# A change to a kernel

A Trainium2 kernel in raw Bass. Each change is traced through the code before it is run; then its result is given, and at the end why.

## The inputs

From the reference program:

~~~python
kernel_name = 'mk_xattn_seq_d2_seqx_r2_8bbab0'
~~~

The reference program's inputs, by name, type and shape:

~~~text
x: float32 [2, 2048, 512]
ctx_1024: float32 [2, 77, 512]
L0_xattn_Wq: float32 [512, 512]
L0_xattn_bq: float32 [512]
L0_xattn_Wk: float32 [512, 512]
L0_xattn_bk: float32 [512]
L0_xattn_Wv: float32 [512, 512]
L0_xattn_bv: float32 [512]
L0_xattn_W1: float32 [2048, 512]
L0_xattn_b1: float32 [2048]
L0_xattn_W2: float32 [512, 2048]
L0_xattn_b2: float32 [512]
L0_xattn_ln_g: float32 [512]
L0_xattn_ln_b: float32 [512]
L1_xattn_ln1_g: float32 [512]
L1_xattn_ln1_b: float32 [512]
L1_xattn_attn_qkv_w: float32 [1536, 512]
L1_xattn_attn_qkv_b: float32 [1536]
L1_xattn_attn_proj_w: float32 [512, 512]
L1_xattn_attn_proj_b: float32 [512]
L1_xattn_ln2_g: float32 [512]
L1_xattn_ln2_b: float32 [512]
L1_xattn_q_w: float32 [512, 512]
L1_xattn_q_b: float32 [512]
L1_xattn_k_w: float32 [512, 512]
L1_xattn_k_b: float32 [512]
L1_xattn_v_w: float32 [512, 512]
L1_xattn_v_b: float32 [512]
L1_xattn_ca_proj_w: float32 [512, 512]
L1_xattn_ca_proj_b: float32 [512]
L1_xattn_ln3_g: float32 [512]
L1_xattn_ln3_b: float32 [512]
L1_xattn_fc_w: float32 [2048, 512]
L1_xattn_fc_b: float32 [2048]
L1_xattn_proj_w: float32 [512, 2048]
L1_xattn_proj_b: float32 [512]
~~~

## The kernel

This version passes the check below. Parts that the changes do not touch are left out, as marked.

~~~python
from contextlib import ExitStack
import concourse.bass as bass
from concourse import mybir
F32 = mybir.dt.float32
F32R = mybir.dt.float32r
BF16 = mybir.dt.bfloat16
ALU = mybir.AluOpType
ACT = mybir.ActivationFunctionType
AX_X = mybir.AxisListType.X
P = 128
B, S, D = 2, 2048, 512
H = 16
DH = D // H
SK = 77
DFF = 2048
TOK = B * S
KT = D // P
G = D // P
HG = H // G
CH = 512
NCH = TOK // CH
TT = CH // P
FT = DFF // P
CPB = S // CH
KEYS = HG * SK
SCALE = float(DH) ** -0.5
EPS = 1e-5
MASKED = -1e30
BANK = 512
# ... lines 30 to 41 stand in the diff
    return not (isinstance(n, int) and n == count - 1)
def raw32(ap):
    return ap.bitcast(F32)
def mm3(pe, out, w_hi, w_lo, x_hi, x_lo, start, stop):
    pe.matmul(out, w_hi, x_hi, start=start, stop=False)
    pe.matmul(out, w_hi, x_lo, start=False, stop=False)
    return pe.matmul(out, w_lo, x_hi, start=False, stop=stop)
class Stage:
    def __init__(self, nc, tag, ctx):
        self.nc, self.tag, self.ctx, self.sems = nc, tag, ctx, []
    def sb(self, name, shape, dt=F32):
        return self.ctx.enter_context(self.nc.sbuf_tensor(f"{self.tag}_{name}", shape, dt))
    def psum(self, name, shape):
        return self.ctx.enter_context(self.nc.psum_tensor(f"{self.tag}_{name}", shape, F32))
    def sem(self, name):
        s = self.nc.alloc_semaphore(f"{self.tag}_{name}")
        self.sems.append(s)
        return s
    def close(self):
        self.nc.clear_and_free_semaphores(self.sems)
        self.nc.all_engine_barrier()
def build_constants(nc, ctx, c):
    def sb(name, shape, dt=F32):
        return ctx.enter_context(nc.sbuf_tensor(name, shape, dt))
    c["ident"] = sb("ident", [P, P])
    c["ident_bf"] = sb("ident_bf", [P, P], BF16)
    c["half_neg"] = sb("half_neg", [P, TT])
    c["eps"] = sb("eps", [P, TT])
    with ExitStack() as own:
        st = Stage(nc, "const", own)
        made = st.sem("made")
        with nc.Block() as block:
            @block.gpsimd
            def _(pool):
                pool.memset(c["ident"][:, :], 0.0).then_inc(made, 1)
                pool.wait_ge(made, 1)
                pool.affine_select(out=c["ident"][:, :], in_=c["ident"][:, :], compare_op=ALU.not_equal,
                                   fill=1.0, base=0, pattern=[[-1, P]], channel_multiplier=1).then_inc(made, 1)
                pool.wait_ge(made, 2)
                pool.tensor_copy(c["ident_bf"][:, :], c["ident"][:, :]).then_inc(made, 1)
# ... lines 82 to 84 left out
        st.close()
class LnTail:
    def __init__(self, st, c, gain, shift, out_t):
        self.c, self.gain, self.shift, self.out_t = c, gain, shift, out_t
# ... lines 89 to 95 left out
        self.psum = st.psum("ln_psum", [P, 2, BANK])
# ... lines 97 to 101 left out
        self.turned = st.sem("turned")
# ... lines 103 to 111 left out
    def pool_rstd(self, pool, n):
# ... lines 113 to 115 left out
        pool.tensor_tensor(self.veps[:, :, :], self.mv[:, :, 1:2], self.c["eps"][:, :].unsqueeze(2),
                           ALU.add).then_inc(self.veps_made, 1)
# ... lines 118 to 120 left out
    def dve_z(self, dve, y, n):
        wait(dve, self.rstd_made, n + 1)
        if not_first(n):
            wait(dve, self.turned, n * KT)
        for t in range(TT):
            dve.tensor_scalar(self.z[:, t, :], y[:, t, :], self.mv[:, t, 0:1], self.rstd[:, t:t + 1],
                              ALU.subtract, ALU.mult).then_inc(self.z_made, 1)
    def pe_turn(self, pe, n):
        wait(pe, self.z_made, n * TT + TT)
        for ft in range(KT):
            wait(pe, self.evacuated, n * KT + ft + 1)
            for t in range(TT):
                last = pe.transpose(self.psum[:, ft % 2, t * P:(t + 1) * P],
                                    self.z[:, t, ft * P:(ft + 1) * P], self.c["ident"][:, :])
            last.then_inc(self.turned, 1)
    def act_credit(self, act):
        act.sem_inc(self.evacuated, 2)
    def act_out(self, act, n):
        for ft in range(KT):
            wait(act, self.turned, n * KT + ft + 1)
            wait(act, self.stored[ft % 2], (n * 2 + ft // 2 + 1) * 16)
            act.activation(self.out[:, ft % 2, :], self.psum[:, ft % 2, :], ACT.Identity,
                           bias=self.shift[:, ft:ft + 1],
                           scale=self.gain[:, ft:ft + 1]).then_inc(self.evacuated, 1)
    def sp_credit(self, sp):
        for s in self.stored:
            sp.sem_inc(s, 16)
    def sp_store(self, sp, n):
        for ft in range(KT):
            wait(sp, self.evacuated, n * KT + ft + 3)
            sp.dma_start(self.out_t[:, ft, bass.ds(n * CH, CH)],
                         self.out[:, ft % 2, :]).then_inc(self.stored[ft % 2], 16)
    def sp_drain(self, sp):
        for s in self.stored:
            sp.wait_ge(s, NCH * 2 * 16 + 16)
class SplitInput:
    def __init__(self, st, src, slots, slot_free, name="x"):
        self.src, self.slots = src, slots
        self.slot_free = slot_free
        self.raw = st.sb(f"{name}_raw", [P, 2, CH])
        self.hi = st.sb(f"{name}_hi", [P, slots, KT, CH], F32R)
        self.lo = st.sb(f"{name}_lo", [P, slots, KT, CH], F32R)
        self.loaded = [st.sem(f"{name}_loaded{i}") for i in range(2)]
        self.hi_made = st.sem(f"{name}_hi_made")
        self.lo_made = st.sem(f"{name}_lo_made")
    def sp_load(self, sp, n):
        for kt in range(KT):
# ... lines 168 to 182 stand in the diff
                              ALU.subtract).then_inc(self.lo_made, 1)
    def make_both(self, eng, n, u):
        self.slot_free(eng, n)
        for kt in range(KT):
            wait(eng, self.loaded[kt % 2], (n * 2 + kt // 2 + 1) * 16)
            eng.tensor_copy(self.hi[:, u % self.slots, kt, :],
                            self.raw[:, kt % 2, :]).then_inc(self.hi_made, 1)
            wait(eng, self.hi_made, n * KT + kt + 1)
            eng.tensor_tensor(self.lo[:, u % self.slots, kt, :], self.raw[:, kt % 2, :],
                              raw32(self.hi[:, u % self.slots, kt, :]),
                              ALU.subtract).then_inc(self.lo_made, 1)
    def pe_ready(self, pe, n):
        wait(pe, self.lo_made, n * KT + KT + 2)
    def halves(self, u, kt, cols):
        u = u % self.slots
        return self.hi[:, u, kt, cols], self.lo[:, u, kt, cols]
class Weights:
    PIECE = 512
    def __init__(self, st, pieces, name="w"):
# ... lines 202 to 206 left out
        self.loaded = [st.sem(f"{name}_loaded{i}") for i in range(2)]
        self.hi_made = st.sem(f"{name}_hi_made")
        self.lo_made = st.sem(f"{name}_lo_made")
    def sp_load(self, sp, first=0, last=None):
        for k in range(first, len(self.pieces) if last is None else last):
            wait(sp, self.lo_made, k - 1)
            sp.dma_start(self.raw[:, k % 2, :], self.pieces[k]).then_inc(self.loaded[k % 2], 16)
    def make_hi(self, eng, copy):
        for k in range(len(self.pieces)):
            eng.wait_ge(self.loaded[k % 2], (k // 2 + 1) * 16)
            copy(self.hi[:, k, :], self.raw[:, k % 2, :]).then_inc(self.hi_made, 1)
    def make_lo(self, eng):
        for k in range(len(self.pieces)):
            eng.wait_ge(self.hi_made, k + 1)
            eng.tensor_tensor(self.lo[:, k, :], self.raw[:, k % 2, :], raw32(self.hi[:, k, :]),
                              ALU.subtract).then_inc(self.lo_made, 1)
    def make_both(self, eng):
        for k in range(len(self.pieces)):
            eng.wait_ge(self.loaded[k % 2], (k // 2 + 1) * 16)
            eng.tensor_copy(self.hi[:, k, :], self.raw[:, k % 2, :]).then_inc(self.hi_made, 1)
            eng.wait_ge(self.hi_made, k + 1)
            eng.tensor_tensor(self.lo[:, k, :], self.raw[:, k % 2, :], raw32(self.hi[:, k, :]),
                              ALU.subtract).then_inc(self.lo_made, 1)
    def halves(self, k, cols=slice(0, 512)):
        return self.hi[:, k, cols], self.lo[:, k, cols]
def load_columns(nc, ctx, d, c):
    cols = ctx.enter_context(nc.sbuf_tensor("vector_columns", [P, d["columns"].shape[1]], F32))
    c["cols"] = cols
    with ExitStack() as own:
        st = Stage(nc, "cols", own)
        loaded = st.sem("loaded")
        with nc.Block() as block:
            @block.sync
            def _(sp):
                sp.dma_start(cols[:, :], d["columns"]).then_inc(loaded, 16)
                sp.wait_ge(loaded, 16)
        st.close()
def stage_ff(nc, tag, c, x_t, residual, w1, w2, b1, b2_row, y_out, norm=None):
    with ExitStack() as ctx:
        st = Stage(nc, tag, ctx)
# ... lines 247 to 261 left out
        hi_done = st.sem("hi_done")
        lo_done = st.sem("lo_done")
# ... lines 264 to 266 left out
        with nc.Block() as block:
            @block.sync
            def _(sp):
# ... lines 270 to 280 left out
                def body(n, u, use):
                    if ln and not_first(n):
                        ln.sp_store(sp, n - 1)
                    if not_last(n):
                        load_residual(n + 1, 1 - u, use + u)
                        x.sp_load(sp, n + 1)
                    wait(sp, y_done, n * TT + TT)
                    sp.dma_start(y_out[:, bass.ds(n * TT, TT), :], y[:, u]).then_inc(y_stored[u], 16)
# ... lines 289 to 295 left out
            def _(pool):
                w.make_both(pool)
                pool.wait_ge(b2_loaded, 16)
                def body(n, u, use):
                    wait(pool, res_loaded[u], (use + 1) * 16)
                    pool.tensor_tensor(y[:, u], y[:, u], b2[:, :].unsqueeze(1).to_broadcast([P, TT, D]),
                                       ALU.add).then_inc(res_biased, 1)
                    if ln and not_first(n):
                        ln.pool_rstd(pool, n - 1)
                over_chunks(pool, body)
                if ln:
                    ln.pool_rstd(pool, NCH - 1)
# ... lines 308 to 311 left out
                def body(n, u, use):
                    for j in range(FT):
                        wait(act, up_done, n * FT + j + 1)
                        wait(act, lo_done, n * FT + j - 1)
                        act.activation(act_out[:, j % 2, :], up[:, j % 2, :], ACT.Gelu,
                                       bias=b1[:, j:j + 1]).then_inc(gelu_done, 1)
                        if ln and j == 8 and not_first(n):
                            ln.act_out(act, n - 1)
# ... lines 320 to 372 left out
                def body(n, u, use):
                    for j in range(FT):
                        up_tile(n, j)
                        if ln and j == 8 and not_first(n):
                            ln.pe_turn(pe, n - 1)
                        if j >= 2:
                            down_tile(n, j - 2)
                    down_tile(n, FT - 2)
                    down_tile(n, FT - 1)
# ... lines 382 to 387 left out
        st = Stage(nc, tag, ctx)
        summed = st.sem("summed")
# ... lines 390 to 402 left out
            att = st.sb("att", [P, 2, KT, CH])
# ... lines 404 to 407 left out
            shifted = st.sem("shifted")
# ... lines 409 to 486 left out
                def body(n, u, use):
                    if w is not None and not_last(n):
                        x.make_hi(act, act.copy, n + 1, 1 - u)
                    if not_first(n):
                        ln.act_out(act, n - 1)
# ... lines 492 to 537 left out
def stage_qkv(nc, tag, c, x_t, w, bias_cols, v_row, qk_out, v_out):
    with ExitStack() as ctx:
        st = Stage(nc, tag, ctx)
# ... lines 541 to 552 left out
        v_done = st.sem("v_done")
        qk_stored = [[st.sem(f"qk_stored{i}{k}") for k in range(4)] for i in range(2)]
        v_stored = st.sem("v_stored")
        with nc.Block() as block:
            @block.sync
            def _(sp):
# ... lines 559 to 576 left out
            def _(pool):
                x.lo_credit(pool)
                x.make_lo(pool, 0, 0)
                def body(n, u, use):
                    if not_last(n):
                        x.make_lo(pool, n + 1, 1 - u)
                over_chunks(pool, body)
            @block.scalar
            def _(act):
                weights.make_hi(act, act.copy)
                x.make_hi(act, act.copy, 0, 0)
                def body(n, u, use):
                    if not_last(n):
                        x.make_hi(act, act.copy, n + 1, 1 - u)
                    for f in range(8):
                        if f % KT == 0:
                            wait(act, qk_stored[u][2 * (f // KT)], use * 16)
                        wait(act, done, 2 * tiles + n * tiles + f + 1)
                        act.activation(hi[:, u, f // KT, f % KT, :], acc[:, f % 4, :], ACT.Identity,
                                       bias=bias_cols[:, f:f + 1]).then_inc(hi_out, 1)
                over_chunks(act, body)
            @block.vector
            def _(dve):
                weights.make_lo(dve)
                dve.wait_ge(row_loaded, 16)
                def body(n, u, use):
                    for f in range(8):
# ... lines 604 to 606 left out
                        dve.scalar_tensor_tensor(out=lo[:, u, f // KT, f % KT, :], in0=acc[:, f % 4, :],
                                                 scalar=bias_cols[:, f:f + 1],
                                                 in1=raw32(hi[:, u, f // KT, f % KT, :]),
                                                 op0=ALU.add, op1=ALU.subtract).then_inc(lo_out, 1)
                    wait(dve, v_stored, n * 16)
                    for t in range(TT):
                        wait(dve, done, 2 * tiles + n * tiles + 8 + t + 1)
                        dve.tensor_tensor(v[:, t, :], acc[:, t, :], row[:, :], ALU.add).then_inc(v_done, 1)
                over_chunks(dve, body)
            @block.tensor
            def _(pe):
                pe.sem_inc(done, 2 * tiles)
                pe.wait_ge(weights.lo_made, len(w))
                def body(n, u, use):
                    x.pe_ready(pe, n)
                    for f in range(8):
                        if f < 4:
                            wait(pe, v_done, (n - 1) * TT + f + 1)
                        else:
                            wait(pe, lo_out, n * 8 + f - 3)
                        for kt in range(KT):
                            cols = slice((f % KT) * P, (f % KT) * P + P)
                            last = mm3(pe, acc[:, f % 4, :], *weights.halves((f // KT) * KT + kt, cols),
                                       *x.halves(u, kt, slice(0, CH)), start=(kt == 0), stop=(kt == KT - 1))
                        last.then_inc(done, 1)
                    for t in range(TT):
                        wait(pe, lo_out, n * 8 + 5 + t)
                        for kt in range(KT):
                            last = mm3(pe, acc[:, t, :], *x.halves(u, kt, slice(t * P, t * P + P)),
                                       *weights.halves(2 * KT + kt), start=(kt == 0), stop=(kt == KT - 1))
                        last.then_inc(done, 1)
# ... lines 638 to 756 stand in the diff
        def steps(body):
            def chunk(n, u, use):
                for t in range(TT):
                    body(n * TT + t, n, t, u, use)
            return chunk
# ... lines 762 to 822 stand in the diff
                                   bias=q_bias[:, g:g + 1]).then_inc(q_hi_done, 1)
# ... lines 824 to 961 stand in the diff
    NW = B * G
    STACK = 3 * DH
    units = [TT * (q + 1) for q in range(NQ)]
    first_unit = [sum(units[:q]) for q in range(NQ)]
    UNITS = sum(units)
    LAG = 5
    items, rows_due = [], []
    for q in range(NQ):
        for h in range(HG):
            for t in range(TT):
                for block_ in range(q + 1):
                    items.append(("scores", q, h, t, block_))
                    if rows_due and len(items) >= rows_due[0][0]:
                        items.append(rows_due.pop(0)[1])
            rows_due.append((len(items) + LAG, ("row", q, h)))
    items += [row for _, row in rows_due]
    ITEMS = len(items)
    row_at = {(it[1], it[2]): i for i, it in enumerate(items) if it[0] == "row"}
    BEFORE = row_at[0, HG - 1] + 1
    STEADY = ITEMS * 2 // 5
    def lot(w, g):
        rest = first_unit[NQ - 1]
        done = {rest - 2: ITEMS - 2, rest: ITEMS, UNITS: ITEMS + STEADY}
        if not_first(w):
            done[0] = STEADY
        else:
            done[0] = BEFORE
            for q in range(1, NQ - 1):
                done[first_unit[q]] = row_at[q, HG - 1] + 1
        marks = sorted(done)
        def by(unit):
            at = max(m for m in marks if m <= unit)
            if at == UNITS:
                return done[UNITS]
            to = min(m for m in marks if m > unit)
            return done[at] + (done[to] - done[at]) * (unit - at) // (to - at)
        for q in range(1, NQ):
            assert by(first_unit[q]) > row_at[q, HG - 1]
        span = range(by(g), by(g + 1))
        return [i for i in span if i < ITEMS or not_last(w, NW)]
# ... lines 1002 to 1004 left out
    with ExitStack() as ctx:
        st = Stage(nc, tag, ctx)
# ... lines 1007 to 1013 left out
        mask32 = st.sb("mask32", [P, P])
# ... lines 1015 to 1019 left out
        total = st.sb("total", [P, CH])
        att = st.sb("att", [P, 2, CH])
# ... lines 1022 to 1026 left out
        ready = st.sem("ready")
# ... lines 1028 to 1030 left out
        max_done = st.sem("max_done")
        diag_done = st.sem("diag_done")
        scored = st.sem("scored")
        exp_done = st.sem("exp_done")
        unit_done = st.sem("unit_done")
        left = st.sem("left")
        inverse_done = st.sem("inverse_done")
        att_done = st.sem("att_done")
        att_stored = [st.sem(f"att_stored{i}") for i in range(2)]
# ... lines 1040 to 1067 left out
                def body(w, u, use):
                    if not_last(w, NW):
                        load(w + 1, 1 - u)
                    b, g = w // G, w % G
                    for q in range(NQ):
                        wait(sp, att_done, chunk_number(w, q) + 1)
                        sp.dma_start(att_out[:, bass.ds(g, 1), bass.ds(b * S + q * CH, CH)],
                                     att[:, q % 2, :].unsqueeze(1)).then_inc(att_stored[q % 2], 16)
# ... lines 1076 to 1130 left out
                def invert(w, q, t):
                    wait(dve, left, chunk_number(w, q) * 2 + 2)
                    cols = slice(t * P, t * P + P)
                    dve.reciprocal(total[:, cols], total[:, cols]).then_inc(inverse_done, 1)
                def leave(w, q):
                    wait(dve, att_stored[q % 2], (w * 2 + q // 2) * 16)
                    wait(dve, inverse_done, (chunk_number(w, q) + 1) * TT)
                    dve.tensor_tensor(att[:, q % 2, :], weighted[:, :], total[:, :], ALU.mult).then_inc(att_done, 1)
# ... lines 1139 to 1158 left out
                def leave(w, q):
                    wait(act, unit_done, unit_number(w, q, units[q]))
                    wait(act, att_done, chunk_number(w, q))
                    act.copy(weighted[:, :], out[:, :]).then_inc(left, 1)
                    act.copy(total[:, :], den[:, :]).then_inc(left, 1)
# ... lines 1164 to 1319 left out
    cols = {"L0_bq": "L0_xattn_bq", "L0_bk": "L0_xattn_bk", "L0_bv": "L0_xattn_bv", "L0_ln_g": "L0_xattn_ln_g",
            "L0_ln_b": "L0_xattn_ln_b", "L0_b1": "L0_xattn_b1", "L1_ln1_g": "L1_xattn_ln1_g",
            "L1_ln1_b": "L1_xattn_ln1_b", "L1_qkv_b": "L1_xattn_attn_qkv_b", "L1_ln2_g": "L1_xattn_ln2_g",
            "L1_ln2_b": "L1_xattn_ln2_b", "L1_q_b": "L1_xattn_q_b", "L1_k_b": "L1_xattn_k_b",
            "L1_v_b": "L1_xattn_v_b", "L1_ln3_g": "L1_xattn_ln3_g", "L1_ln3_b": "L1_xattn_ln3_b",
            "L1_fc_b": "L1_xattn_fc_b"}
# ... lines 1326 to 1355 left out
~~~

## The check

Each version is built for the chip and then run in the instruction-level simulator with its race detector on. The run must end, and the outputs must be finite and agree with the reference within bounds. A version can fail by a data race, a semaphore race, a deadlock, NaN or inf, wrong values, a read of memory that it has not written, or a refusal by the build. The simulator fills memory that was never written with NaN and refuses most reads of bytes that still belong to an earlier tile.

## Change 1, to the kernel above

~~~diff
--- before.py
+++ after.py
@@ -30,12 +30,13 @@
 def wait(eng, sem, value):
     if not isinstance(value, int) or value > 0:
         eng.wait_ge(sem, value)
-def over_chunks(eng, body, count=NCH):
+def over_chunks(eng, body, count=NCH, last=1):
     body(0, 0, 0)
-    with eng.Fori(0, (count - 2) // 2) as i:
+    with eng.Fori(0, (count - 1 - last) // 2) as i:
         body(2 * i + 1, 1, i)
         body(2 * i + 2, 0, i + 1)
-    body(count - 1, 1, count // 2 - 1)
+    for n in range(count - last, count):
+        body(n, n % 2, n // 2)
 def not_first(n):
     return not (isinstance(n, int) and n == 0)
 def not_last(n, count=NCH):
@@ -168,15 +169,16 @@
             wait(sp, self.lo_made, n * KT + kt + 1)
             sp.dma_start(self.raw[:, kt % 2, :],
                          self.src[:, kt, bass.ds(n * CH, CH)]).then_inc(self.loaded[kt % 2], 16)
-    def make_hi(self, eng, copy, n, u):
-        self.slot_free(eng, n)
-        for kt in range(KT):
+    def make_hi(self, eng, copy, n, u, kts=range(KT)):
+        if 0 in kts:
+            self.slot_free(eng, n)
+        for kt in kts:
             wait(eng, self.loaded[kt % 2], (n * 2 + kt // 2 + 1) * 16)
             copy(self.hi[:, u % self.slots, kt, :], self.raw[:, kt % 2, :]).then_inc(self.hi_made, 1)
     def lo_credit(self, eng):
         eng.sem_inc(self.lo_made, 2)
-    def make_lo(self, eng, n, u):
-        for kt in range(KT):
+    def make_lo(self, eng, n, u, kts=range(KT)):
+        for kt in kts:
             wait(eng, self.hi_made, n * KT + kt + 1)
             eng.tensor_tensor(self.lo[:, u % self.slots, kt, :], self.raw[:, kt % 2, :],
                               raw32(self.hi[:, u % self.slots, kt, :]),
@@ -638,119 +640,53 @@
                 over_chunks(pe, body)
         st.close()
 def stage_cross(nc, tag, c, x_t, wq, q_bias, ctx_t, wk, k_bias, wv, v_bias, att_out, causal):
-    with ExitStack() as outer:
-        st = Stage(nc, tag, outer)
+    with ExitStack() as ctx:
+        st = Stage(nc, tag, ctx)
         k_hi = st.sb("k_hi", [P, B, G, KEYS], F32R)
         k_lo = st.sb("k_lo", [P, B, G, KEYS], F32R)
         v = st.sb("v", [SK, B, D])
+        mask32 = st.sb("mask32", [P, SK])
         mask = st.sb("mask", [P, NCH, SK], BF16)
-        with ExitStack() as ctx:
-            cs = Stage(nc, f"{tag}_ctx", ctx)
-            ctx_sb = cs.sb("ctx", [P, KT, B * SK])
-            wk_sb = cs.sb("wk", [P, KT, D])
-            wv_sb = cs.sb("wv", [P, KT, D])
-            mask32 = cs.sb("mask32", [P, SK])
-            kp = cs.psum("kp", [P, G, BANK])
-            vp = cs.psum("vp", [P, B, BANK])
-            loaded = cs.sem("loaded")
-            zeroed = cs.sem("zeroed")
-            mask_made = cs.sem("mask_made")
-            k_summed = cs.sem("k_summed")
-            v_summed = cs.sem("v_summed")
-            hi_done = cs.sem("hi_done")
-            lo_done = cs.sem("lo_done")
-            v_done = cs.sem("v_done")
-            with nc.Block() as block:
-                @block.sync
-                def _(sp):
-                    sp.dma_start(ctx_sb[:, :, :], ctx_t).then_inc(loaded, 16)
-                    for kt in range(KT):
-                        sp.dma_start(wk_sb[:, kt, :], wk[kt]).then_inc(loaded, 16)
-                        sp.dma_start(wv_sb[:, kt, :], wv[kt]).then_inc(loaded, 16)
-                @block.gpsimd
-                def _(pool):
-                    pool.memset(mask[:, :, :], 0.0).then_inc(mask_made, 1)
-                    if causal:
-                        pool.memset(mask32[:, :], 0.0).then_inc(mask_made, 1)
-                        pool.wait_ge(mask_made, 2)
-                        pool.affine_select(out=mask32[:, :], in_=mask32[:, :], compare_op=ALU.is_ge,
-                                           fill=MASKED, base=0, pattern=[[-1, SK]],
-                                           channel_multiplier=1).then_inc(mask_made, 1)
-                        pool.wait_ge(mask_made, 3)
-                        for b in range(B):
-                            pool.tensor_copy(mask[:, b * CPB, :], mask32[:, :]).then_inc(mask_made, 1)
-                @block.vector
-                def _(dve):
-                    dve.memset(raw32(k_hi[:, :, :, :]), 0.0).then_inc(zeroed, 1)
-                    dve.memset(raw32(k_lo[:, :, :, :]), 0.0).then_inc(zeroed, 1)
-                    for g in range(G):
-                        for h in range(HG):
-                            part = slice(h * DH, h * DH + DH)
-                            dve.wait_ge(hi_done, g * HG + h + 1)
-                            keys = slice(h * SK, h * SK + SK)
-                            dve.scalar_tensor_tensor(
-                                out=k_lo[part, :, g, keys],
-                                in0=kp[part, g, 0:B * SK].rearrange("p (b k) -> p b k", b=B),
-                                scalar=k_bias[part, g:g + 1], in1=raw32(k_hi[part, :, g, keys]),
-                                op0=ALU.add, op1=ALU.subtract).then_inc(lo_done, 1)
-                    for b in range(B):
-                        dve.wait_ge(v_summed, b + 1)
-                        dve.tensor_copy(v[:, b, :], vp[0:SK, b, :]).then_inc(v_done, 1)
-                @block.scalar
-                def _(act):
-                    act.wait_ge(zeroed, 2)
-                    for g in range(G):
-                        act.wait_ge(k_summed, g + 1)
-                        for h in range(HG):
-                            part = slice(h * DH, h * DH + DH)
-                            act.activation(k_hi[part, :, g, h * SK:h * SK + SK],
-                                           kp[part, g, 0:B * SK].rearrange("p (b k) -> p b k", b=B),
-                                           ACT.Identity, bias=k_bias[part, g:g + 1]).then_inc(hi_done, 1)
-                @block.tensor
-                def _(pe):
-                    pe.wait_ge(loaded, 16 * (1 + 2 * KT))
-                    for g in range(G):
-                        for kt in range(KT):
-                            last = pe.matmul(kp[:, g, 0:B * SK], wk_sb[:, kt, g * P:g * P + P], ctx_sb[:, kt, :],
-                                             start=(kt == 0), stop=(kt == KT - 1))
-                        last.then_inc(k_summed, 1)
-                    for b in range(B):
-                        for kt in range(KT):
-                            last = pe.matmul(vp[0:SK, b, :], ctx_sb[:, kt, b * SK:b * SK + SK], wv_sb[:, kt, :],
-                                             start=(kt == 0), stop=(kt == KT - 1))
-                        last.then_inc(v_summed, 1)
-            cs.close()
+        probs_t = st.sb("probs_t", [P, 2, H, CH])
+        wk_sb = probs_t[:, 0, 0:KT, :]
+        wv_sb = probs_t[:, 0, KT:2 * KT, :]
+        ctx_sb = probs_t[:, 1, 0:KT, 0:B * SK]
+        ctx_loaded = st.sem("ctx_loaded")
+        zeroed = st.sem("zeroed")
+        mask_made = st.sem("mask_made")
+        k_summed = st.sem("k_summed")
+        v_summed = st.sem("v_summed")
+        k_hi_done = st.sem("k_hi_done")
+        k_lo_done = st.sem("k_lo_done")
+        v_done = st.sem("v_done")
         q_done = st.sem("q_done")
-        scored = st.sem("scored")
-        x = SplitInput(st, x_t, 2, lambda eng, n: wait(eng, scored, n * TT + TT))
+        x = SplitInput(st, x_t, 2, lambda eng, n: wait(eng, q_done, (n - 1) * G))
         weights = Weights(st, wq)
         q_hi = st.sb("q_hi", [P, 2, G, CH], F32R)
         q_lo = st.sb("q_lo", [P, 2, G, CH], F32R)
-        e = st.sb("e", [P, 2, H, SK])
-        probs = st.sb("probs", [P, 2, H, SK])
-        probs_t = st.sb("probs_t", [SK, H, P])
+        e = st.sb("e", [P, TT, H, SK])
         v_now = st.sb("v_now", [SK, 2, D])
         biggest = st.sb("biggest", [P, H])
-        total = st.sb("total", [P, H])
+        shift = st.sb("shift", [P, H])
+        total = st.sb("total", [P, 2, H])
         inverse = st.sb("inverse", [P, 2, H])
-        att = st.sb("att", [P, 2, G, CH])
+        att = st.sb("att", [P, 2, CH])
         scores = st.psum("scores", [P, G, BANK])
         qp = st.psum("qp", [P, BANK])
-        turned_p = st.psum("turned_p", [SK, 2, BANK])
+        turned_p = st.psum("turned_p", [P, 2, BANK])
         att_p = st.psum("att_p", [P, BANK])
+        scored = st.sem("scored")
         q_hi_done = st.sem("q_hi_done")
         q_lo_done = st.sem("q_lo_done")
         max_done = st.sem("max_done")
-        shifted = st.sem("shifted")
+        shift_done = st.sem("shift_done")
         exp_done = st.sem("exp_done")
-        sum_done = st.sem("sum_done")
         inverse_done = st.sem("inverse_done")
         probs_done = st.sem("probs_done")
         turned = st.sem("turned")
-        left_act = st.sem("left_act")
-        left_dve = st.sem("left_dve")
+        left = st.sem("left")
         v_ready = st.sem("v_ready")
-        summed = st.sem("summed")
+        weighed = st.sem("weighed")
         att_done = st.sem("att_done")
         att_stored = [st.sem(f"att_stored{i}") for i in range(2)]
         last_m = NCH * TT - 1
@@ -762,61 +698,83 @@
         def ago(m, n, t, u, lag):
             if isinstance(m, int) and m < lag:
                 return None
-            return (n, t - lag, u) if t >= lag else (n - 1, t - lag + TT, 1 - u)
+            return (m - lag, n, t - lag, u) if t >= lag else (m - lag, n - 1, t - lag + TT, 1 - u)
+        def has_x(n):
+            return not (isinstance(n, int) and n >= NCH - 2)
+        def weighed_at(n, t):
+            if not not_first(n) or t < TT // 2:
+                return ()
+            return range((t - TT // 2) * 2, (t - TT // 2) * 2 + 2)
         with nc.Block() as block:
             @block.sync
             def _(sp):
+                sp.dma_start(ctx_sb, ctx_t).then_inc(ctx_loaded, 16)
+                for kt in range(KT):
+                    sp.dma_start(wk_sb[:, kt, :], wk[kt]).then_inc(ctx_loaded, 16)
+                for kt in range(KT):
+                    sp.dma_start(wv_sb[:, kt, :], wv[kt]).then_inc(ctx_loaded, 16)
                 weights.sp_load(sp)
                 x.sp_load(sp, 0)
                 x.sp_load(sp, 1)
-                def body(n, u, use):
-                    if not (isinstance(n, int) and n >= NCH - 2):
+                def store(n):
+                    for g in range(G):
+                        wait(sp, att_done, n * G + g + 2)
+                        sp.dma_start(att_out[:, g, bass.ds(n * CH, CH)], att[:, g % 2]).then_inc(att_stored[g % 2], 16)
+                def body(n, u, use):
+                    if has_x(n):
                         x.sp_load(sp, n + 2)
-                    wait(sp, att_done, n * TT + TT)
-                    sp.dma_start(att_out[:, :, bass.ds(n * CH, CH)], att[:, u]).then_inc(att_stored[u], 16)
-                body(0, 0, 0)
-                with sp.Fori(0, (NCH - 4) // 2) as i:
-                    body(2 * i + 1, 1, i)
-                    body(2 * i + 2, 0, i + 1)
-                for n in range(NCH - 3, NCH):
-                    body(n, n % 2, n // 2)
+                    if not_first(n):
+                        store(n - 1)
+                over_chunks(sp, body, last=3)
+                store(NCH - 1)
                 for s in att_stored:
-                    sp.wait_ge(s, NCH // 2 * 16)
+                    sp.wait_ge(s, NCH * G // 2 * 16)
             @block.gpsimd
             def _(pool):
                 x.lo_credit(pool)
-                pool.sem_inc(probs_done, 2)
-                x.make_lo(pool, 0, 0)
+                pool.memset(mask[:, :, :], 0.0).then_inc(mask_made, 1)
+                if causal:
+                    pool.memset(mask32[:, :], 0.0).then_inc(mask_made, 1)
+                    pool.wait_ge(mask_made, 2)
+                    pool.affine_select(out=mask32[:, :], in_=mask32[:, :], compare_op=ALU.is_ge,
+                                       fill=MASKED, base=0, pattern=[[-1, SK]],
+                                       channel_multiplier=1).then_inc(mask_made, 1)
+                    pool.wait_ge(mask_made, 3)
+                    for b in range(B):
+                        pool.tensor_copy(mask[:, b * CPB, :], mask32[:, :]).then_inc(mask_made, 1)
+                for n in range(2):
+                    x.make_lo(pool, n, n)
+                pool.wait_ge(v_done, B)
+                def normalize(m, n, t, u):
+                    wait(pool, inverse_done, m + 1)
+                    pool.tensor_tensor(e[:, t], e[:, t],
+                                       inverse[:, t % 2, :].unsqueeze(2).to_broadcast([P, H, SK]),
+                                       ALU.mult).then_inc(probs_done, 1)
                 def body(m, n, t, u, use):
                     if t == 0:
-                        if not_last(n):
-                            x.make_lo(pool, n + 1, 1 - u)
-                        wait(pool, summed, n * TT + TT)
+                        wait(pool, weighed, (n + 1) * G)
                         pool.tensor_copy(v_now[:, u, :],
                                          v[:, bass.ds(n // CPB, 1), :]).then_inc(v_ready, 1)
                     past = ago(m, n, t, u, 1)
                     if past:
-                        normalize(m - 1, past)
-                def normalize(m, at):
-                    slot = at[1] % 2
-                    wait(pool, inverse_done, m + 1)
-                    wait(pool, turned, (m - 1) * G)
-                    pool.tensor_tensor(probs[:, slot], e[:, slot],
-                                       inverse[:, slot, :].unsqueeze(2).to_broadcast([P, H, SK]),
-                                       ALU.mult).then_inc(probs_done, 1)
-                over_chunks(pool, steps(body))
-                normalize(last_m, (NCH - 1, TT - 1, 1))
+                        normalize(*past)
+                    if has_x(n):
+                        x.make_lo(pool, n + 2, u, (t,))
+                over_chunks(pool, steps(body), last=3)
+                normalize(last_m, NCH - 1, TT - 1, 1)
             @block.scalar
             def _(act):
+                act.wait_ge(zeroed, 2)
+                for g in range(G):
+                    act.wait_ge(k_summed, g + 1)
+                    for h in range(HG):
+                        part = slice(h * DH, h * DH + DH)
+                        act.activation(k_hi[part, :, g, h * SK:h * SK + SK],
+                                       scores[part, g, 0:B * SK].rearrange("p (b k) -> p b k", b=B),
+                                       ACT.Identity, bias=k_bias[part, g:g + 1]).then_inc(k_hi_done, 1)
                 weights.make_hi(act, act.copy)
                 x.make_hi(act, act.copy, 0, 0)
-                def leave(m):
-                    for i, g in enumerate((0, 1, 2)):
-                        wait(act, turned, m * G + g + 1)
-                        if g == 0:
-                            wait(act, summed, 2 * TT + m)
-                        act.copy(probs_t[:, g * HG:g * HG + HG, :],
-                                 turned_p[:, g % 2, :]).then_inc(left_act, 1)
+                x.make_hi(act, act.copy, 1, 1)
                 def q_out(k, n, g, u):
                     wait(act, q_done, k + 1)
                     act.activation(q_hi[:, u, g, :], qp[:, :], ACT.Identity,
@@ -824,138 +782,172 @@
                 for g in range(G):
                     q_out(g, 0, g, 0)
                 def body(m, n, t, u, use):
-                    if t == 0 and not_last(n):
-                        x.make_hi(act, act.copy, n + 1, 1 - u)
-                    wait(act, shifted, m + 1)
-                    act.activation(e[:, t % 2], e[:, t % 2], ACT.Exp, scale=SCALE).then_inc(exp_done, 1)
+                    wait(act, turned, (m - 3) * G)
+                    wait(act, inverse_done, m - 1)
+                    for g in range(G):
+                        wait(act, shift_done, m * G + g + 1)
+                        for h in range(g * HG, g * HG + HG):
+                            last = act.activation(e[:, t, h, :], scores[:, g, (h % HG) * SK:(h % HG) * SK + SK],
+                                                  ACT.Exp, bias=shift[:, h:h + 1], scale=SCALE,
+                                                  accum_out=total[:, t % 2, h:h + 1])
+                        last.then_inc(exp_done, 1)
                     if not_last(n):
                         q_out((n + 1) * G + t, n + 1, t, 1 - u)
-                    if ago(m, n, t, u, 1):
-                        leave(m - 1)
-                over_chunks(act, steps(body))
-                leave(last_m)
+                    if has_x(n):
+                        x.make_hi(act, act.copy, n + 2, u, (t,))
+                over_chunks(act, steps(body), last=3)
             @block.vector
             def _(dve):
+                dve.memset(raw32(k_hi[:, :, :, :]), 0.0).then_inc(zeroed, 1)
+                dve.memset(raw32(k_lo[:, :, :, :]), 0.0).then_inc(zeroed, 1)
+                for g in range(G):
+                    for h in range(HG):
+                        part = slice(h * DH, h * DH + DH)
+                        dve.wait_ge(k_hi_done, g * HG + h + 1)
+                        keys = slice(h * SK, h * SK + SK)
+                        dve.scalar_tensor_tensor(
+                            out=k_lo[part, :, g, keys],
+                            in0=scores[part, g, 0:B * SK].rearrange("p (b k) -> p b k", b=B),
+                            scalar=k_bias[part, g:g + 1], in1=raw32(k_hi[part, :, g, keys]),
+                            op0=ALU.add, op1=ALU.subtract).then_inc(k_lo_done, 1)
+                for b in range(B):
+                    dve.wait_ge(v_summed, b + 1)
+                    dve.tensor_copy(v[:, b, :], turned_p[0:SK, b, :]).then_inc(v_done, 1)
                 weights.make_lo(dve)
-                def sums(m, slot):
-                    wait(dve, exp_done, m + 1)
-                    dve.tensor_reduce(total[:, :], e[:, slot], AX_X, ALU.add).then_inc(sum_done, 1)
-                    wait(dve, sum_done, m + 1)
-                    dve.reciprocal(inverse[:, slot, :], total[:, :]).then_inc(inverse_done, 1)
-                def att_leave(m, at):
-                    n, t, u = at
-                    if t == 0 and not (isinstance(n, int) and n < 2):
-                        wait(dve, att_stored[u], 16 * (n // 2))
-                    wait(dve, summed, 2 * TT + m + 1)
-                    dve.tensor_tensor(att[:, u, :, t * P:t * P + P], att_p[:, :].rearrange("p (g q) -> p g q", g=G),
-                                      v_bias.unsqueeze(2).to_broadcast([P, G, P]), ALU.add).then_inc(att_done, 1)
+                dve.sem_inc(att_done, 1)
+                def invert(m, n, t, u):
+                    wait(dve, exp_done, m * G + G)
+                    wait(dve, probs_done, m - 1)
+                    dve.reciprocal(inverse[:, t % 2, :], total[:, t % 2, :]).then_inc(inverse_done, 1)
+                def att_leave(n, g):
+                    wait(dve, att_stored[g % 2], 16 * (n * 2 + g // 2))
+                    wait(dve, weighed, 2 * G + n * G + g + 1)
+                    dve.tensor_scalar(att[:, g % 2, :], att_p[:, :], v_bias[:, g:g + 1], None,
+                                      ALU.add).then_inc(att_done, 1)
                 def q_out(k, n, g, u):
                     wait(dve, q_hi_done, k + 1)
                     dve.scalar_tensor_tensor(out=q_lo[:, u, g, :], in0=qp[:, :], scalar=q_bias[:, g:g + 1],
                                              in1=raw32(q_hi[:, u, g, :]), op0=ALU.add,
                                              op1=ALU.subtract).then_inc(q_lo_done, 1)
-                def leave(m):
-                    wait(dve, turned, m * G + G)
-                    dve.tensor_copy(probs_t[:, 3 * HG:H, :], turned_p[:, 1, :]).then_inc(left_dve, 1)
+                def maxima(m, g):
+                    hs = slice(g * HG, g * HG + HG)
+                    wait(dve, scored, m * G + g + 1)
+                    dve.tensor_reduce(biggest[:, hs], scores[:, g, 0:KEYS].rearrange("p (h k) -> p h k", h=HG),
+                                      AX_X, ALU.max).then_inc(max_done, 1)
+                    wait(dve, max_done, m * G + g + 1)
+                    dve.tensor_scalar(shift[:, hs], biggest[:, hs], -SCALE, None, ALU.mult).then_inc(shift_done, 1)
+                def leave(m, n, t, u, g):
+                    if g == 0 and t == 0:
+                        wait(dve, weighed, (n + 1) * G)
+                    wait(dve, turned, m * G + g + 1)
+                    dve.tensor_copy(probs_t[0:SK, u, g * HG:g * HG + HG, t * P:t * P + P],
+                                    turned_p[0:SK, g % 2, :].rearrange("k (h q) -> k h q", h=HG)).then_inc(left, 1)
                 for g in range(G):
                     q_out(g, 0, g, 0)
                 def body(m, n, t, u, use):
                     past, older = ago(m, n, t, u, 1), ago(m, n, t, u, 2)
-                    if past:
-                        sums(m - 1, past[1] % 2)
-                    view = scores[:, :, 0:KEYS].rearrange("p g (h k) -> p g h k", h=HG)
-                    wait(dve, scored, 2 * TT + m + 1)
-                    dve.tensor_reduce(biggest[:, :].rearrange("p (g h) -> p g h", g=G), view, AX_X,
-                                      ALU.max).then_inc(max_done, 1)
-                    wait(dve, max_done, m + 1)
-                    wait(dve, probs_done, m + 1)
                     for g in range(G):
-                        hs = slice(g * HG, g * HG + HG)
-                        last = dve.tensor_tensor(e[:, t % 2, hs, :],
-                                                 scores[:, g, 0:KEYS].rearrange("p (h k) -> p h k", h=HG),
-                                                 biggest[:, hs].unsqueeze(2).to_broadcast([P, HG, SK]),
-                                                 ALU.subtract)
-                    last.then_inc(shifted, 1)
-                    if older:
-                        att_leave(m - 2, older)
-                    if not_last(n):
-                        q_out((n + 1) * G + t, n + 1, t, 1 - u)
-                    if past:
-                        leave(m - 1)
+                        maxima(m, g)
+                        if g == 0 and past:
+                            invert(*past)
+                        if g < 2 and older:
+                            leave(*older, g)
+                    for g in (2, 3):
+                        if older:
+                            leave(*older, g)
+                        if g == 2 and not_last(n):
+                            q_out((n + 1) * G + t, n + 1, t, 1 - u)
+                    for g in weighed_at(n, t):
+                        att_leave(n - 1, g)
                 over_chunks(dve, steps(body))
-                sums(last_m, 1)
-                att_leave(last_m - 1, (NCH - 1, TT - 2, 1))
-                leave(last_m)
-                att_leave(last_m, (NCH - 1, TT - 1, 1))
+                invert(last_m, NCH - 1, TT - 1, 1)
+                for t in (TT - 2, TT - 1):
+                    for g in range(G):
+                        leave(last_m - TT + 1 + t, NCH - 1, t, 1, g)
+                for g in range(G):
+                    att_leave(NCH - 1, g)
             @block.tensor
             def _(pe):
-                pe.sem_inc(scored, 2 * TT)
-                pe.sem_inc(summed, 2 * TT)
+                pe.sem_inc(weighed, 2 * G)
+                pe.wait_ge(ctx_loaded, 16 * (1 + KT))
+                for g in range(G):
+                    for kt in range(KT):
+                        last = pe.matmul(scores[:, g, 0:B * SK], wk_sb[:, kt, g * P:g * P + P], ctx_sb[:, kt, :],
+                                         start=(kt == 0), stop=(kt == KT - 1))
+                    last.then_inc(k_summed, 1)
+                pe.wait_ge(ctx_loaded, 16 * (1 + 2 * KT))
+                for b in range(B):
+                    for kt in range(KT):
+                        last = pe.matmul(turned_p[0:SK, b, :], ctx_sb[:, kt, b * SK:b * SK + SK], wv_sb[:, kt, :],
+                                         start=(kt == 0), stop=(kt == KT - 1))
+                    last.then_inc(v_summed, 1)
                 pe.wait_ge(weights.lo_made, len(wq))
-                def project(k, n, g, u):
-                    if g == 0:
+                def project(k, n, g, u, kts):
+                    if kts[0] == 0:
                         x.pe_ready(pe, n)
-                    wait(pe, q_lo_done, k)
-                    for kt in range(KT):
+                        wait(pe, q_lo_done, k)
+                    for kt in kts:
                         last = mm3(pe, qp[:, :], *weights.halves(kt, slice(g * P, g * P + P)),
                                    *x.halves(u, kt, slice(0, CH)), start=(kt == 0), stop=(kt == KT - 1))
-                    last.then_inc(q_done, 1)
-                def score(m, n, t, u):
-                    wait(pe, shifted, m)
-                    wait(pe, q_lo_done, n * G + G)
+                    if kts[-1] == KT - 1:
+                        last.then_inc(q_done, 1)
+                def score(m, n, t, u, g):
+                    wait(pe, exp_done, (m - 1) * G + g + 1)
+                    if g == 0 and t == 0:
+                        wait(pe, q_lo_done, n * G + G)
                     cols = slice(t * P, t * P + P)
+                    at = (slice(None), bass.ds(n // CPB, 1), g)
+                    masked = causal and t == 0
+                    last = mm3(pe, scores[:, g, 0:KEYS], q_hi[:, u, g, cols], q_lo[:, u, g, cols],
+                               k_hi[at], k_lo[at], start=True, stop=not masked)
+                    if masked:
+                        last = pe.matmul(scores[:, g, 0:KEYS], c["ident_bf"][:, :],
+                                         mask[:, bass.ds(n, 1), :].to_broadcast([P, HG, SK]),
+                                         start=False, stop=True)
+                    last.then_inc(scored, 1)
+                def turn(m, n, t, u, g):
+                    if g == 0:
+                        wait(pe, probs_done, m + 1)
+                    wait(pe, left, m * G + g - 1)
+                    for h in range(HG):
+                        last = pe.transpose(turned_p[0:SK, g % 2, h * P:h * P + P],
+                                            e[:, t, g * HG + h, :], c["ident"][:, :])
+                    last.then_inc(turned, 1)
+                def weigh(n, u, g):
+                    wait(pe, v_ready, n + 1)
+                    wait(pe, left, (n + 1) * TT * G)
+                    wait(pe, att_done, n * G + g + 1)
+                    for h in range(HG):
+                        head = g * HG + h
+                        last = pe.matmul(att_p[h * DH:h * DH + DH, :],
+                                         v_now[:, u, head * DH:head * DH + DH], probs_t[0:SK, u, head, :],
+                                         start=True, stop=True)
+                    last.then_inc(weighed, 1)
+                for g in range(G):
+                    project(g, 0, g, 0, range(KT))
+                pe.wait_ge(k_lo_done, H)
+                pe.wait_ge(v_done, B)
+                pe.wait_ge(mask_made, 3 + B if causal else 1)
+                def body(m, n, t, u, use):
+                    older = ago(m, n, t, u, 2)
+                    ready = list(weighed_at(n, t))
                     for g in range(G):
-                        at = (slice(None), bass.ds(n // CPB, 1), g)
-                        masked = causal and t == 0
-                        last = mm3(pe, scores[:, g, 0:KEYS], q_hi[:, u, g, cols], q_lo[:, u, g, cols],
-                                   k_hi[at], k_lo[at], start=True, stop=not masked)
-                        if masked:
-                            last = pe.matmul(scores[:, g, 0:KEYS], c["ident_bf"][:, :],
-                                             mask[:, bass.ds(n, 1), :].to_broadcast([P, HG, SK]),
-                                             start=False, stop=True)
-                    last.then_inc(scored, 1)
-                def turn(m, slot):
-                    wait(pe, probs_done, m + 3)
+                        score(m, n, t, u, g)
+                        if g < 2 and older:
+                            turn(*older, g)
+                    for half in range(2):
+                        if not_last(n):
+                            project((n + 1) * G + t, n + 1, t, 1 - u, range(half * KT // 2, (half + 1) * KT // 2))
+                        if older:
+                            turn(*older, 2 + half)
+                        if ready:
+                            weigh(n - 1, 1 - u, ready[half])
+                over_chunks(pe, steps(body))
+                for t in (TT - 2, TT - 1):
                     for g in range(G):
-                        if g < 2:
-                            if g == 0:
-                                wait(pe, left_act, 3 * m)
-                            else:
-                                wait(pe, left_dve, m)
-                        else:
-                            wait(pe, left_act, 3 * m + g - 1)
-                        for h in range(HG):
-                            last = pe.transpose(turned_p[:, g % 2, h * P:h * P + P],
-                                                probs[:, slot, g * HG + h, :], c["ident"][:, :])
-                        last.then_inc(turned, 1)
-                def weigh(m, at):
-                    n, t, u = at
-                    wait(pe, left_act, 3 * m + 3)
-                    wait(pe, left_dve, m + 1)
-                    wait(pe, v_ready, n + 1)
-                    wait(pe, att_done, m)
-                    for g in range(G):
-                        for h in range(HG):
-                            head = g * HG + h
-                            last = pe.matmul(att_p[h * DH:h * DH + DH, g * P:g * P + P],
-                                             v_now[:, u, head * DH:head * DH + DH], probs_t[:, head, :],
-                                             start=True, stop=True)
-                    last.then_inc(summed, 1)
+                        turn(last_m - TT + 1 + t, NCH - 1, t, 1, g)
                 for g in range(G):
-                    project(g, 0, g, 0)
-                def body(m, n, t, u, use):
-                    past, older = ago(m, n, t, u, 1), ago(m, n, t, u, 2)
-                    score(m, n, t, u)
-                    if older:
-                        weigh(m - 2, older)
-                    if not_last(n):
-                        project((n + 1) * G + t, n + 1, t, 1 - u)
-                    if past:
-                        turn(m - 1, past[1] % 2)
-                over_chunks(pe, steps(body))
-                weigh(last_m - 1, (NCH - 1, TT - 2, 1))
-                turn(last_m, 1)
-                weigh(last_m, (NCH - 1, TT - 1, 1))
+                    weigh(NCH - 1, 1, g)
         st.close()
 def stage_self(nc, tag, c, qk, v_in, att_out):
     NQ = S // CH
~~~

### Trace

1. The diff, hunk by hunk.
   - `over_chunks`: gains `last`, which moves the loop bound and the tail.
   - `SplitInput.make_hi` and `make_lo`: gain `kts`; `slot_free` is called only with kt 0.
   - `stage_cross` setup: the inner stage goes, and `wk_sb`, `wv_sb`, `ctx_sb` become views of `probs_t` (now [P,2,16,512]). Keys sum in `scores`, values in `turned_p`. New semaphores are `ctx_loaded`, `k_hi_done`, `k_lo_done`, `shift_done`, `left` and `weighed`. `e` has TT slots, `att` two group slots.
   - SP: loads ctx, wk, wv on `ctx_loaded`; stores per group.
   - Pool: builds the mask, normalises `e` in place, makes x halves piecewise.
   - ACT: key outputs, then Exp from PSUM with `bias=shift` and `accum_out=total`.
   - DVE: key low halves, v, `maxima`, `invert`, `leave`, `att_leave`.
   - PE: key and value matmuls, then `score`, `turn`, split `project`, and `weigh` per group.

2. Loop helper. NCH = 8. With last=1 the trip count is 6//2 = 3, covering chunks 1..6, then 7. With last=3 it is 4//2 = 2, covering 1..4, then 5, 6, 7 with slots 1, 0, 1. Both cover every chunk once, and `has_x` is false only for the integers 6 and 7.

3. Does SBUF hold it? Bytes per partition:
   - probs_t 65536, e 19712, k_hi and k_lo 19712, v 4096, mask32 308, mask 1232: 110596.
   - x raw 4096 and halves 32768: 147460.
   - Weights, four 512-wide pieces: 4096+16384, giving 167940.
   - q_hi and q_lo 32768, v_now 4096, small tiles 384, att 4096: 209284.
   - Constants 512+256+32, and about 100 columns (400): 210484.

   The Trainium skill's SBUF page gives 224 KiB less 16 KiB of scratch, about 208 KiB. About 2.3 KiB remain. PSUM is 4+1+2+1 = 8 banks, exactly full.

4. x pieces. `slot_free` for n waits `q_done >= (n-1)*G`, so chunk n-2 is projected before its slot is rewritten. For n=2 that is 4, the end of chunk 0. `sp_load` waits `lo_made >= n*KT+kt+1` with credit 2, so piece k waits for k-2. `pe_ready` wants n*4+6, all four low halves plus the credit. ACT makes piece t of n+2 in body t and Pool follows, so the order closes.

5. Softmax slots. ACT at step m waits `turned >= (m-3)*G`: at m=4 that is 4, step 0 turned out of `e[:,0]`. `inverse_done >= m-1` frees `total[:, t%2]`. PE's `score` waits `exp_done >= (m-1)*G+g+1`, so bank g was read by ACT, and DVE's read came before `shift_done`. `invert` waits `probs_done >= m-1`, covering Pool's read of the inverse at m-2. `turn` waits `left >= m*G+g-1`, freeing bank g%2 two turns back. All close.

6. Chunk tail. `leave` at t=0, g=0 waits `weighed >= (n+1)*G`: with credit 8, chunk 2 needs 12, so chunk 0 has been weighed. `weigh` waits `left >= (n+1)*16`, `v_ready >= n+1` and `att_done >= n*G+g+1`. `att_done` has credit 1, so that means the previous group left `att_p`. `store` waits n*G+g+2, the group itself. `att_leave` waits `att_stored[g%2] >= 16*(2n+g//2)`, all earlier stores of that slot; only one store per semaphore is in flight. The final wait is 8*4//2*16 = 256, matching 16 stores each.

7. Is there a cycle? At step m PE runs score 0, turn(m-2,0), score 1, turn(m-2,1), scores 2 and 3, then half a project, turn 2, the other half, turn 3. DVE leaves 0 and 1 between its maxima, leaves 2, takes `q_out`, and leaves 3. `q_out` needs ACT's q output, which needs PE's second half; PE has only turn 2 before that, needing `left` 4(m-2)+1, already given. SP's load of n+2 ends after Pool's piece 1, at t=1, before `att_leave` at t=3 wants store 0. No cycle appears.

8. Aliased loads. `wk_sb`, `wv_sb` and `ctx_sb` sit in separate parts of `probs_t`: slot 0 heads 0..3, slot 0 heads 4..7, slot 1 heads 0..3. `leave` overwrites them only after `turned`, which PE raises behind the key and value matmuls. PE completes matmuls in program order, so the overwrite is ordered. `scores` is reused after `k_lo_done >= 16`, `turned_p` after `v_done >= 2`. The mask wait is 3+B = 5: 1+1+1+2 increments. These close.

9. Does PE know ctx and wk have landed? SP issues, without a wait between them, `dma_start(ctx_sb, ctx_t).then_inc(ctx_loaded, 16)`, four wk loads and then four wv loads, all on `ctx_loaded`: nine DMAs, 144 in total. PE first does `pe.wait_ge(ctx_loaded, 16 * (1 + KT))`, which is 80. The removed code waited only for 16*(1+2*KT) = 144, when every DMA has finished. Now 80 is meant as "ctx and four wk", but the wv loads are already in flight and add to the same count. Could queue order save it? The Trainium skill's DMA page says completion is not FIFO per issuing engine, that the 16 increments come from engines finishing independently, and that two DMAs in flight on one semaphore can let a wait pass before the earlier has fully landed. For instance, wk[3] may lack engine 15's last share while wv[0] has supplied one increment; the count reads 80.

10. Does anything else order the wv loads behind that wait? SP has no wait between the two `for kt` loops, and nothing PE does holds SP. So the wv increments are unordered with the wait of 80. The matmul on `wk_sb[:, 3, ...]` may then read bytes not landed. The second wait, 144, is the total and sound. Elsewhere the kernel uses `loaded[kt % 2]` and separate `qk_stored` semaphores, which keep this from arising.

11. Ranking. The counts, slots and space close. The one open fault is the partial wait on `ctx_loaded`, present on every build of the program since it depends on program structure. It also implies a possible data race on `probs_t`, but the ambiguous wait comes first: different increments can meet it. A semaphore race is forecast, at PE's first wait in the cross stage.

Verdict before the run: it fails with a semaphore race (chance of passing: 10 in 100).

### Result

The version failed with a semaphore race.

~~~text
SemaphoreRace: PE (I-2128) waits for semaphore $100 ca0_ctx_loaded >= 80, which can be met by SP (I-120) (incremented it to 16), SP (I-121) (incremented it to 32), SP (I-122) (incremented it to 48), SP (I-123) (incremented it to 64), SP (I-124) (incremented it to 80) and also by SP (I-124) (incremented it to 80), SP (I-125) (incremented it to 96), SP (I-126) (incremented it to 112), SP (I-127) (incremented it to 128), SP (I-128) (incremented it to 144): on hardware the wait may pass after either.
~~~

## Trying a fix

Steps 9 and 10 found this: PE's I-2128 waits for 80, which ctx and four wk loads (I-120 to I-124) meet, as do increments of the last wk load I-124 and the wv loads I-125 to I-128. A separate semaphore for wv makes 80 a total and keeps the early wait.

~~~diff
--- before.py
+++ after.py
@@ -653,4 +653,5 @@
         ctx_sb = probs_t[:, 1, 0:KT, 0:B * SK]
         ctx_loaded = st.sem("ctx_loaded")
+        wv_loaded = st.sem("wv_loaded")
         zeroed = st.sem("zeroed")
         mask_made = st.sem("mask_made")
@@ -713,5 +714,5 @@
                     sp.dma_start(wk_sb[:, kt, :], wk[kt]).then_inc(ctx_loaded, 16)
                 for kt in range(KT):
-                    sp.dma_start(wv_sb[:, kt, :], wv[kt]).then_inc(ctx_loaded, 16)
+                    sp.dma_start(wv_sb[:, kt, :], wv[kt]).then_inc(wv_loaded, 16)
                 weights.sp_load(sp)
                 x.sp_load(sp, 0)
@@ -876,5 +877,5 @@
                                          start=(kt == 0), stop=(kt == KT - 1))
                     last.then_inc(k_summed, 1)
-                pe.wait_ge(ctx_loaded, 16 * (1 + 2 * KT))
+                pe.wait_ge(wv_loaded, 16 * KT)
                 for b in range(B):
                     for kt in range(KT):
~~~

`ctx_loaded` now receives exactly 80 from five DMAs and `wv_loaded` exactly 64 from four, so both PE waits ask for a whole total and no other increment can meet them. The value matmuls still need ctx, which PE has already waited for. The patch costs one semaphore and no SBUF. What remains is a later fault in the large rewrite that the first race hid; the slot and tail counts recounted in the trace close. Chance of passing: 86 in 100.

The patched version passed the check.

The run confirms that 80 and 64 as whole totals satisfy the check, and no later fault showed; the patched version was not run on a chip. The patch cures the fault: it keeps PE's early start on the key matmuls and all nine loads in flight together, and gives up nothing of the change but one more semaphore. No other printed wait shows the same slip.

## Why change 1 failed

A partial count on one semaphore names no transfer while other DMAs that increment it are in flight with nothing that orders them behind the counted ones. The rule is on the Trainium skill's DMA page: completion is not FIFO per issuing engine, and the engines of a DMA finish independently. The removed stage shared its semaphore `loaded` in the same way, but its PE waited only for the full total. It follows that on a chip PE could read unlanded `wk_sb` or `ctx_sb` bytes; this was not run on one.

The trace in hindsight. The forecast was right. Step 9 decided it, with step 10 excluding any other order; both hold. Step 3's sum 210484 leaves about 2,300 bytes. Step 3 leaned on left-out lines for the buffers of `Weights` and on a guess of about 100 columns; the patched version, with the same buffers, settles that the space suffices. Step 7 is wrong that PE has only turn 2 before the second half of a project: from t = 2 on, in every chunk but the first and the last, `weigh(n - 1, 1 - u, ready[0])` stands there too. Its waits ask for `left` and `att_done` counts that DVE gives in earlier bodies, so there is still no cycle. The pass also settles, for the checker, the doubts of steps 4 to 8 on slots, cycles and aliasing. The possible data race on `probs_t` in step 11 comes from the same partial wait, and the check reports none in the patched version.

To carry over. When a change splits a wait for all of several DMAs into an earlier, partial one, check that no DMA outside that part increments the same semaphore before the wait is met; otherwise the partial count does not say which transfers landed.
